# Moving the steady-state V projection evacuation from the vector engine to the scalar engine, with its save accounting

A Trainium2 kernel in raw Bass, reviewed for correctness before it was run.

## The reference

~~~python
import numpy as np
import jax
import jax.numpy as jnp
def _softmax(x, axis=-1):
    return jax.nn.softmax(x, axis=axis)
def _gelu(x):
    return jax.nn.gelu(x, approximate=True)
def _silu(x):
    return jax.nn.silu(x)
def _sigmoid(x):
    return jax.nn.sigmoid(x)
def _layernorm(x, axis=-1, eps=1e-05):
    m = jnp.mean(x, axis=axis, keepdims=True)
    v = jnp.var(x, axis=axis, keepdims=True)
    return (x - m) / jnp.sqrt(v + eps)
def _scatter_add(tgt, idx, src, axis=0):
    return tgt.at[idx].add(src)
def _segment_sum(src, seg, n):
    return jax.ops.segment_sum(src, seg, n)
kernel_name = 'mk_xattn_seq_d1_seqx_r2_4d67ff'
def setup_inputs(seed: int=0):
    np.random.seed(seed)
    _w = jnp.asarray
    def _rec_inputs():
        import jax
        import jax.numpy as jnp
        _rk = jax.random.key(seed)
        x = -0.0002928 + 1 * jax.random.normal(jax.random.fold_in(_rk, 1), (8, 224, 512), jnp.float32)
        _lenS = 224 - jax.random.randint(jax.random.fold_in(_rk, 7), (8,), 0, max(1, 224 // 4) + 1, jnp.int32)
        _lenS2 = 750 - jax.random.randint(jax.random.fold_in(_rk, 8), (8,), 0, max(1, 750 // 4) + 1, jnp.int32)
        _ctx_1024P = jax.random.normal(jax.random.fold_in(_rk, 11), (8, 16, 512), jnp.float32)
        _ctx_1024c = jax.random.dirichlet(jax.random.fold_in(_rk, 511), 0.3 * jnp.ones((16,), jnp.float32), (8, 750))
        _ctx_1024t = jnp.einsum('bsk,bkd->bsd', _ctx_1024c, _ctx_1024P)
        _ctx_1024t = _ctx_1024t * jax.lax.rsqrt(jnp.mean(jnp.square(_ctx_1024t)) + 1e-12) * 0.953939
        ctx_1024 = -1.39393e-06 + 0.999914 * (_ctx_1024t + 0.3 * jax.random.normal(jax.random.fold_in(_rk, 611), (8, 750, 512), jnp.float32))
        return (x, ctx_1024)
    x, ctx_1024 = _rec_inputs()
    def _L0_xattn_setup():
        import jax, jax.numpy as jnp
        import numpy as np
        D_MODEL = 512
        HEADS = 16
        D_K = D_MODEL // HEADS
        key = jax.random.key(seed)
        ks = jax.random.split(key, 12)
        B, S = (2, 1024)
        s = 1.0 / np.sqrt(D_MODEL)
        return {'queries': jax.random.normal(ks[0], (B, S, D_MODEL), jnp.float32), 'keys': jax.random.normal(ks[1], (B, S, D_MODEL), jnp.float32), 'values': jax.random.normal(ks[2], (B, S, D_MODEL), jnp.float32), 'Wq': jax.random.normal(ks[3], (D_MODEL, D_MODEL), jnp.float32) * s, 'bq': jnp.zeros((D_MODEL,), jnp.float32), 'Wk': jax.random.normal(ks[4], (D_MODEL, D_MODEL), jnp.float32) * s, 'bk': jnp.zeros((D_MODEL,), jnp.float32), 'Wv': jax.random.normal(ks[5], (D_MODEL, D_MODEL), jnp.float32) * s, 'bv': jnp.zeros((D_MODEL,), jnp.float32), 'Wo': jax.random.normal(ks[6], (D_MODEL, D_MODEL), jnp.float32) * s, 'bo': jnp.zeros((D_MODEL,), jnp.float32), 'gamma': jnp.ones((D_MODEL,), jnp.float32), 'beta': jnp.zeros((D_MODEL,), jnp.float32)}
    _L0_xattn_all = _L0_xattn_setup()
    _L0_xattn_in = {k: v for k, v in _L0_xattn_all.items() if k in ('Wq', 'bq', 'Wk', 'bk', 'Wv', 'bv', 'Wo', 'bo', 'gamma', 'beta')}
    del _L0_xattn_all
    return {'x': x, 'ctx_1024': ctx_1024, 'L0_xattn_Wq': _L0_xattn_in['Wq'], 'L0_xattn_bq': _L0_xattn_in['bq'], 'L0_xattn_Wk': _L0_xattn_in['Wk'], 'L0_xattn_bk': _L0_xattn_in['bk'], 'L0_xattn_Wv': _L0_xattn_in['Wv'], 'L0_xattn_bv': _L0_xattn_in['bv'], 'L0_xattn_Wo': _L0_xattn_in['Wo'], 'L0_xattn_bo': _L0_xattn_in['bo'], 'L0_xattn_gamma': _L0_xattn_in['gamma'], 'L0_xattn_beta': _L0_xattn_in['beta']}
def reference(x, ctx_1024, L0_xattn_Wq, L0_xattn_bq, L0_xattn_Wk, L0_xattn_bk, L0_xattn_Wv, L0_xattn_bv, L0_xattn_Wo, L0_xattn_bo, L0_xattn_gamma, L0_xattn_beta):
    import jax
    import jax.numpy as jnp
    def _L0_xattn_ref(queries, keys, values, Wq, bq, Wk, bk, Wv, bv, Wo, bo, gamma, beta):
        import jax, jax.numpy as jnp
        import numpy as np
        D_MODEL = 512
        HEADS = 16
        D_K = D_MODEL // HEADS
        B, Nq, D = queries.shape
        Nk = keys.shape[1]
        q = (queries @ Wq.T + bq).reshape(B, Nq, HEADS, D_K).transpose(0, 2, 1, 3)
        k = (keys @ Wk.T + bk).reshape(B, Nk, HEADS, D_K).transpose(0, 2, 1, 3)
        v = (values @ Wv.T + bv).reshape(B, Nk, HEADS, D_K).transpose(0, 2, 1, 3)
        att = jnp.einsum('bhqd,bhkd->bhqk', q, k) / np.sqrt(D_K).astype(np.float32)
        att = jax.nn.softmax(att, axis=-1)
        out = jnp.einsum('bhqk,bhkd->bhqd', att, v)
        out = out.transpose(0, 2, 1, 3).reshape(B, Nq, HEADS * D_K)
        out = out @ Wo.T + bo
        out = queries + out
        mean = jnp.mean(out, axis=-1, keepdims=True)
        var = jnp.var(out, axis=-1, keepdims=True)
        out = (out - mean) / jnp.sqrt(var + 1e-05) * gamma + beta
        return out
    x = _L0_xattn_ref(x, ctx_1024, ctx_1024, L0_xattn_Wq, L0_xattn_bq, L0_xattn_Wk, L0_xattn_bk, L0_xattn_Wv, L0_xattn_bv, L0_xattn_Wo, L0_xattn_bo, L0_xattn_gamma, L0_xattn_beta)
    return x
_drawn_inputs = setup_inputs
def setup_inputs(seed=0):
    import zlib
    import numpy as np
    out = dict(_drawn_inputs(seed))
    spreads = {'L0_xattn_bq': (0.0, 0.422),
     'L0_xattn_bk': (0.0, 0.8),
     'L0_xattn_bv': (0.0, 0.1),
     'L0_xattn_bo': (0.0, 0.1),
     'L0_xattn_gamma': (1.0, 0.2),
     'L0_xattn_beta': (0.0, 0.1)}
    factors = {}
    for name, (base, spread) in spreads.items():
        noise = np.random.default_rng([zlib.crc32(name.encode()), seed]).standard_normal(out[name].shape)
        drawn = base * np.exp(spread * noise) if base else spread * noise
        out[name] = jnp.asarray(drawn.astype(out[name].dtype))
    for name, factor in factors.items():
        out[name] = (out[name] * factor).astype(out[name].dtype)
    return out
~~~

## The kernel before

This version passed the check below.

Parts that the change does not touch are left out, as marked.

~~~python
from contextlib import ExitStack
import concourse.bass as bass
from concourse import mybir
F32 = mybir.dt.float32
F16 = mybir.dt.float16
ALU = mybir.AluOpType
ACT = mybir.ActivationFunctionType
AX = mybir.AxisListType
WSCALE = 16.0
DMA = 16
def build(nc, x, ctx_tokens, Wq, bq, Wk, bk, Wv, bv, Wo, bo, gamma, beta, out):
    B, NQ, D = x.shape
    NK = ctx_tokens.shape[1]
    HEADS = 16
    DK = D // HEADS
    P = 128
    DT = D // P
    QP = NQ // 2
    KT = 6
    KP = NK // KT
    KH = NK // 2
    HG = P // DK
    UNITS = HEADS // HG
    UNIT = 2 * HG
    STEPS = UNIT * UNITS
    LAST = B - 1
    SCORE_SCALE = 1.0 / (WSCALE * WSCALE * float(DK) ** 0.5)
    SPLIT_ROWS = ((0, 0), (1, 0), (0, 1))
    STACK_ROWS = DK * len(SPLIT_ROWS)
    STACK_DMAS = 4
    CTX_PARTS = (slice(0, 112), slice(112, KP))
    BANK_COLS = 512
    RING = 2
    PIECES = 3 * HG
    WARM_UP = 8
    MAX_SCALE = 1024.0
    NU = B * UNITS
    VECTOR_HEADS = (HG * (NU - 1) - 2, HG * (NU - 1) - 1)
    assert QP * 2 == NQ and KP * KT == NK and UNITS % 2 == 0 and STACK_ROWS + HG <= P and KT == 6
    VISIT = 1
    OWN = {0: ("K", 2, 1), 3: ("K", 3, 1), 4: ("Q", 2), 5: ("V", 3), 7: ("V", 4), 8: ("Q", 3), 11: ("V", 5)}
    NEXT = {2: ("ctxT", 0), 6: ("ctxT", 1), 10: ("ctxT", 2), 12: ("xT", 0), 13: ("K", 0, 0), 14: ("ctxT", 3), 15: ("V", 0),
            16: ("ctxT", 4), 19: ("K", 1, 0), 20: ("ctxT", 5), 22: ("V", 1), 23: ("xT", 1), 24: ("K", 0, 1), 26: ("Q", 0),
            27: ("V", 2), 28: ("Q", 1), 29: ("K", 1, 1), 30: ("K", 2, 0), 31: ("K", 3, 0)}
    OUTPUT = {18: ("O", 0), 21: ("O", 1)}
    TASK_BANKS = 2
    VISIT_BANK = VISIT % TASK_BANKS
    EARLY_V = [t[1] for t in NEXT.values() if t[0] == "V"]
    assert OWN.keys() | NEXT.keys() | OUTPUT.keys() == {s for s in range(STEPS) if s % UNIT != VISIT} and UNIT % TASK_BANKS == 0
    assert not OWN.keys() & NEXT.keys() and not (OWN.keys() | NEXT.keys()) & OUTPUT.keys()
    O_STEPS = sorted(OUTPUT)
    STAGES = {**{("attend", k): (2, VISIT) for k in range(KT)}, "sum_keys": (2, VISIT), "copy": (2, 2), ("invert", 0): (2, 3),
              ("invert", 1): (2, 4), "scale": (2, 5), "high": (2, 6), "low": (2, 7)}
    TAIL = {NU - 2: {**{("attend", k): max(k, 1) for k in range(KT)}, "sum_keys": 5, "copy": 6, ("invert", 0): 7, ("invert", 1): 8,
                     "scale": 9, "high": 10, "low": 10},
            NU - 1: {"copy": 11, ("invert", 0): 12, ("invert", 1): 13, "scale": 14, "high": 15, "low": 16}}
    HIGH_STEP, LOW_STEP = STAGES["high"][1], STAGES["low"][1]
    LN_STEP = 3 * UNIT
    SUM_STEPS = ((1, 4, 0), (1, 5, 1), (1, 7, 2), (2, 0, 3))
    assert UNIT + LOW_STEP < O_STEPS[0] and O_STEPS[1] < 2 * UNIT + HIGH_STEP
    STEP_OF = {t: s for s, t in {**OWN, **NEXT, **OUTPUT}.items()}
    SPLIT_KINDS = ("ctxT", "xT", "K", "Q", "W")
    prologue = ([("xT", 0), ("xT", 1)] + [("ctxT", i) for i in range(3)] + [("W", "k", k) for k in range(DT)]
                + [("ctxT", i) for i in range(3, KT)] + [("K", 0, 0), ("W", "q", 0), ("W", "q", 1), ("K", 0, 1),
                   ("W", "q", 2), ("W", "q", 3), ("K", 1, 0), ("Q", 0), ("W", "v", 0), ("W", "v", 1), ("W", "v", 2), ("W", "v", 3),
                   ("K", 1, 1), ("W", "o", 0), ("W", "o", 1), ("W", "o", 2), ("W", "o", 3), ("Q", 1), ("K", 2, 0), ("V", 0), ("K", 3, 0), ("V", 1), ("V", 2)])
    PRO = len(prologue)
    PRO_BIASES = prologue.index(("K", 0, 0))
    def tasks_of(b):
        known = isinstance(b, int)
        found = dict(OWN) if not known or b < B else {}
        found.update(NEXT if not known or b < LAST else {})
        found.update(OUTPUT if not known or b > 0 else {})
        return found
    def is_last(u):
        return isinstance(u, int) and u == NU - 1
    def vector_sums(n):
        return isinstance(n, int) and n in VECTOR_HEADS
    def sums_on_gpsimd(n):
        return n - sum(i < n for i in VECTOR_HEADS) if isinstance(n, int) else n
    def has_next(b):
        return NEXT.items() <= tasks_of(b).items()
    def has_output(b):
        return OUTPUT.items() <= tasks_of(b).items()
    def iteration_tasks(b):
        found, splits = {}, 0
        for place, (s, t) in enumerate(sorted(tasks_of(b).items())):
            found[s] = (t, place, splits)
            splits += t[0] in SPLIT_KINDS
        return found
    def tasks_before(b):
        if isinstance(b, int):
            return PRO + sum(len(tasks_of(i)) for i in range(b))
        return PRO - len(OUTPUT) + (len(OWN) + len(NEXT) + len(OUTPUT)) * b
    def splits_before(b):
        return len([t for t in prologue if t[0] in SPLIT_KINDS]) + len([t for t in {**OWN, **NEXT}.values() if t[0] in SPLIT_KINDS]) * b
    def inputs_of(t):
        if t not in NEXT.values() or t[0] not in "KQV":
            return []
        if t[0] == "V":
            return [("ctxT", t[1])]
        return [("xT", 0), ("xT", 1)] if t[0] == "Q" else [("ctxT", i) for i in range(3 * t[2], 3 * t[2] + 3)]
    def batch_of(t, s, b):
        return b - 1 if s in OUTPUT else b + 1 if s in NEXT else b
    def saved_by(b, step):
        found = sorted(tasks_of(b))
        if step < 0:
            return -1 if step == -2 and not (isinstance(b, int) and b == 0) else 0
        return sum(s <= step for s in found)
    with ExitStack() as stack:
        def sb(name, shape, dt=F32):
            return stack.enter_context(nc.sbuf_tensor(name, shape, dt))
        def psum(name, shape):
            return stack.enter_context(nc.psum_tensor(name, shape, F32))
        def sem(name):
            return stack.enter_context(nc.semaphore(name))
# ... lines 117 to 122 left out
        PRO_BANKS = len(pro_banks)
        SUMS = 256
# ... lines 125 to 129 left out
        KQ = NK + NQ
# ... lines 131 to 148 left out
        mean_var = sb("mean_var", [P, 2, 2])
        var_eps = sb("var_eps", [P, 2])
        rstd = sb("rstd", [P, 2])
        eps = sb("eps", [P, 1])
        minus_half = sb("minus_half", [P, 1])
        bias_rows = y[0:3 * DT, 0, 0:P]
        bias16 = {w: sb(f"b{w}16", [P, DT]) for w in "qkv"}
        rows = {n: sb(f"{n}_row", [P, D]) for n in ("gamma", "beta", "bo")}
        ident = sb("ident", [P, P])
        ctx_loaded, x_loaded = [sem(f"ctx_loaded{i}") for i in range(2)], sem("x_loaded")
        w_loaded = {w: sem(f"w{w}_loaded") for w in "qkvo"}
        bias_loaded, rows_loaded, bias_turned = sem("bias_loaded"), sem("rows_loaded"), sem("bias_turned")
        resid_loaded = sem("resid_loaded")
        stacked = [[sem(f"stacked{g}_{h}") for h in range(HG)] for g in range(UNITS)]
        stored = sem("stored")
        scores_ready, maxima_turned, scoresT_ready = sem("scores_ready"), sem("maxima_turned"), sem("scoresT_ready")
        task_ready, attn_ready, sums_ready = sem("task_ready"), sem("attn_ready"), sem("sums_ready")
        maxima_saved, probs_ready, attn_copied = sem("maxima_saved"), sem("probs_ready"), sem("attn_copied")
        high_saved, attn_high_saved = sem("high_saved"), sem("attn_high_saved")
        top_ready, task_saved = sem("top_ready"), sem("task_saved")
        top_zero = sem("top_zero")
        recip_ready, attn_scaled, attn_low_saved = sem("recip_ready"), sem("attn_scaled"), sem("attn_low_saved")
        last_sums_ready, last_scaled, last_ready = sem("last_sums_ready"), sem("last_scaled"), sem("last_ready")
        stats_ready, mean_ready, centered, bias_ready = sem("stats_ready"), sem("mean_ready"), sem("centered"), sem("bias_ready")
        ones_ready, ident_zero, ident_ready = sem("ones_ready"), sem("ident_zero"), sem("ident_ready")
        pick_zero, pick_ready = sem("pick_zero"), sem("pick_ready")
        pair_sums_ready, two_sums_ready, head_sums_ready = sem("pair_sums_ready"), sem("two_sums_ready"), sem("head_sums_ready")
        const_ready, resid_ready, var_eps_ready, rstd_ready = sem("const_ready"), sem("resid_ready"), sem("var_eps_ready"), sem("rstd_ready")
        y_scaled, y_ready = sem("y_scaled"), sem("y_ready")
        def need(eng, s, value):
            if not isinstance(value, int) or value > 0:
                eng.wait_ge(s, value)
        def dram(t, b):
            return t[b] if isinstance(b, int) else t[bass.ds(b, 1)].rearrange("a t d -> (a t) d")
        def batches(eng, iteration):
            iteration(0, 0)
            with eng.Fori(0, (LAST - 2) // 2) as pair:
# ... lines 186 to 189 left out
        def unit_before(b, g, back):
            u = UNITS * b + g - back
            return u if not isinstance(u, int) or 0 <= u < NU else None
        def due(stage, b, s):
            if isinstance(b, int) and b == B:
                return [(u, u % UNITS) for u in TAIL if TAIL[u].get(stage) == s]
            back, at = STAGES[stage]
            u = unit_before(b, s // UNIT, back)
            return [(u, (s // UNIT - back) % UNITS)] if s % UNIT == at and u is not None else []
        def head_and_tiles(u, piece):
            if is_last(u):
                return piece % HG, piece // HG
            return piece // 3, piece % 3
        def has_step(b, s):
            return not isinstance(b, int) or 0 <= STEPS * b + s < STEPS * B
        def task_bank(b, s):
            return ps_task[:, O_STEPS.index(s) if isinstance(b, int) and b == B else s % TASK_BANKS]
        def to_save(b, s):
            at, of = (s - 1, b) if s else (STEPS - 1, b - 1)
            if isinstance(of, int) and of < 0 or at not in tasks_of(of):
                return None
            t, place, splits = iteration_tasks(of)[at]
            return t, tasks_before(of) + place, splits_before(of) + splits, task_bank(of, at), batch_of(t, at, of), at in NEXT
        def visit_before(b, s):
            if isinstance(b, int) and b == B:
                return NU - 2
            at = s - TASK_BANKS
            tasks = tasks_of(b)
            while at >= 0 and at not in tasks and at % UNIT != VISIT:
                at -= TASK_BANKS
            return unit_before(b, at // UNIT, 2) if at >= 0 and at % UNIT == VISIT else None
        def pieces_of(s):
            i = s % UNIT
            return (2 * i - 4, 2 * i - 3) if i >= 2 else ()
        def split_views(t, bank, part):
            kind = t[0]
            if kind == "ctxT":
                i = t[1]
                return ctxT[:, part, :, KP * i:KP * i + KP], bank[:, 0:DT * KP].rearrange("p (k t) -> p k t", k=DT), None
            if kind == "xT":
                i = t[1]
                return xT[:, part, :, QP * i:QP * i + QP], bank[:, 0:DT * QP].rearrange("p (k t) -> p k t", k=DT), None
            if kind == "W":
                return wT[t[1]][:, part, t[2], :], bank[:, :], None
            g = t[1]
            if kind == "K":
# ... lines 236 to 239 left out
        def _(sp):
            def load_ctx(b, half):
                tokens = dram(ctx_tokens, b).rearrange("(k p) d -> p k d", p=KP)
                tiles = slice(KT // 2 * half, KT // 2 * half + KT // 2)
                for part in CTX_PARTS:
# ... lines 245 to 271 left out
            load_w("o", Wo)
            sp.wait_ge(task_saved, prologue.index(("Q", 0)) + 1)
            fill_stack(0)
            for half in range(2):
                load_ctx(1, half)
            load_x(1)
            for name, v in (("gamma", gamma), ("beta", beta), ("bo", bo)):
                sp.dma_start(rows[name][0:QP], v.partition_broadcast(QP)).then_inc(rows_loaded, DMA)
            sp.wait_ge(task_saved, prologue.index(("Q", 1)) + 1)
            fill_stack(1)
            load_resid(0)
            def iteration(b, parity):
                tasks = iteration_tasks(b)
                before = tasks_before(b)
# ... lines 286 to 297 left out
                if 0 in tasks:
                    for g in (2, 3):
                        sp.wait_ge(task_saved, after(("K", g, 1), ("Q", g)))
                        fill_stack(g)
                if more_loads:
# ... lines 303 to 308 left out
                if has_next(b):
                    sp.wait_ge(task_saved, after(("K", 0, 0), ("K", 0, 1), ("Q", 0)))
                    fill_stack(0)
                if has_output(b):
                    store_half(1)
                if has_next(b):
                    sp.wait_ge(task_saved, after(("K", 1, 0), ("K", 1, 1), ("Q", 1)))
                    fill_stack(1)
                if has_output(b) and has_step(b, 0):
# ... lines 318 to 322 left out
        def _(pe):
# ... lines 324 to 382 left out
            def scores_keymajor(u, g, piece):
                h, j = head_and_tiles(u, piece)
                if piece == 0:
                    pe.wait_ge(maxima_saved, u + 1)
                elif piece == 1:
                    need(pe, probs_ready, PIECES * u)
                else:
                    pe.wait_ge(probs_ready, PIECES * u + piece - 1)
                for i in range(2):
                    k = 2 * j + i
                    last = nc.tensor.matmul(ps_scoresT[0:KP, piece % 2, NQ * i:NQ * i + NQ],
                                            stacks[:, g, h, KP * k:KP * k + KP], stacks[:, g, h, Qc],
                                            start=True, stop=True)
                last.then_inc(scoresT_ready, 1)
            def attend(u, g, k, batch, of_batch):
                if k == 0:
                    pe.wait_ge(probs_ready, PIECES * (u + 1))
                if g == 0 and k not in EARLY_V:
                    place = next(place for t, place, _ in iteration_tasks(batch).values() if t == ("V", k))
                    pe.wait_ge(task_saved, tasks_before(batch) + place + 1)
                for h in range(HG):
                    c = DK * h
                    last = nc.tensor.matmul(ps_attn[c:c + DK, 0:NQ], v[of_batch][0:KP, k, P * g + c:P * g + c + DK],
                                            probsT[0:KP, g % 2, h, k, :], start=(k == 0), stop=(k == KT - 1),
                                            tile_position=(0, c))
                last.then_inc(attn_ready, 1)
            def attend_last(k):
                u, g = NU - 1, UNITS - 1
                pe.wait_ge(probs_ready, PIECES * u + HG * (k // 2 + 1))
                for bank, signal in ((0, attn_ready), (1, sums_ready)):
                    for h in range(HG):
                        c = DK * h
                        last = nc.tensor.matmul(ps_scores[c:c + DK, 0, BANK_COLS * bank:BANK_COLS * bank + NQ],
                                                v[LAST % 2][0:KP, k, P * g + c:P * g + c + DK] if bank == 0 else ones[0:KP, :],
                                                probsT[0:KP, g % 2, h, k, :], start=(k == 0), stop=(k == KT - 1),
                                                tile_position=(0, c))
                    if bank == 0 or k == KT - 1:
                        last.then_inc(signal, 1)
            def sum_keys(u, g):
                pe.wait_ge(head_sums_ready, sums_on_gpsimd(HG * (u + 1)))
                if isinstance(u, int):
                    need(pe, last_sums_ready, sum(n < HG * (u + 1) for n in VECTOR_HEADS))
                for h in range(HG):
                    c = DK * h
                    last = nc.tensor.matmul(ps_attn[c:c + DK, SUMS:SUMS + NQ], ones[0:KP, :], head_sums[0:KP, g % 2, h, :],
                                            start=True, stop=True, tile_position=(0, c))
                last.then_inc(sums_ready, 1)
            pe.wait_ge(ident_ready, 1)
            for _ in range(WARM_UP):
                nc.tensor.matmul(ps_scoresT[:, 0, 0:P], ident[:], ident[:], start=True, stop=True)
            for n, t in enumerate(prologue):
                if n >= PRO_BANKS:
                    pe.wait_ge(task_saved, n - PRO_BANKS + 1)
                if n == PRO_BIASES:
                    pe.wait_ge(bias_loaded, 3 * DMA)
                    nc.tensor.transpose(ps_scoresT[:, 0, 0:3 * DT], bias_rows[:], ident[0:3 * DT, 0:3 * DT]).then_inc(bias_turned, 1)
                if t[0] in "KQ":
                    own = [("xT", 1)] if t[0] == "Q" else [("ctxT", 3 * t[2] + 2)]
                    pe.wait_ge(task_saved, max(prologue.index(i) for i in own + [("W", t[0].lower(), DT - 1)]) + 1)
                task(t, n, pro_banks[n % PRO_BANKS], 0)
            pe.wait_ge(task_saved, max(n for n in range(PRO) if n % PRO_BANKS < len(score_banks)) + 1)
            pe.wait_ge(pick_ready, 1)
            pe.wait_ge(ones_ready, 1)
            scores(0, 0)
            def iteration(b, parity):
                tasks = iteration_tasks(b)
                before = tasks_before(b)
                for s in range(STEPS):
# ... lines 451 to 453 left out
                    u = unit_before(b, g, 1)
                    if u is not None:
                        if s % UNIT == 0:
                            turn_maxima(u, (g - 1) % UNITS)
                        for piece in pieces_of(s):
                            scores_keymajor(u, (g - 1) % UNITS, piece)
                    if due(("attend", 0), b, s) and not (isinstance(b, int) and b == B):
                        pe.wait_ge(task_saved, before + saved_by(b, s - TASK_BANKS))
                    for k in range(KT):
                        for u, g_u in due(("attend", k), b, s):
                            attend(u, g_u, k, b if g >= 2 else b - 1, parity if g >= 2 else 1 - parity)
                    for u, g_u in due("sum_keys", b, s):
                        sum_keys(u, g_u)
# ... lines 467 to 470 left out
                    if s in tasks:
                        t, place, _ = tasks[s]
                        pe.wait_ge(task_saved, before + max([saved_by(b, s - TASK_BANKS)] + [tasks[STEP_OF[i]][1] + 1 for i in inputs_of(t)]))
                        visited = visit_before(b, s)
                        if visited is not None:
                            pe.wait_ge(attn_copied, visited + 1)
                        if isinstance(b, int) and b == B:
                            project_output(t[1], task_bank(b, s), [UNITS - 1], b - 1).then_inc(task_ready, 1)
                        else:
                            task(t, before + place, task_bank(b, s), batch_of(t, s, b))
                    if isinstance(b, int) and b == B and s == 2 * UNIT - 1:
                        pe.wait_ge(task_saved, before)
                        pe.wait_ge(attn_copied, NU - 1)
                        for at, (t, _, _) in tasks.items():
                            project_output(t[1], task_bank(b, at), range(UNITS - 1), b - 1)
            batches(pe, iteration)
        @block.scalar
        def _(act):
            def high_part(t, n, bank):
                if t[0] not in SPLIT_KINDS:
                    return
                act.wait_ge(task_ready, n + 1)
                dst, src, b16 = split_views(t, bank, 0)
                if b16 is not None:
                    nc.scalar.activation(dst, src, ACT.Identity, bias=b16).then_inc(high_saved, 1)
                else:
                    nc.scalar.activation(dst, src, ACT.Copy, scale=WSCALE if t[0] == "W" else 1.0).then_inc(high_saved, 1)
            def save_maxima(u, g):
                act.wait_ge(maxima_turned, u + 1)
                nc.scalar.activation(stacks[STACK_ROWS:STACK_ROWS + HG, g, :, Qc],
                                     ps_scoresT[0:HG, 0:1, 0:NQ].broadcast_to([HG, HG, NQ]),
                                     ACT.Copy, scale=1.0 / MAX_SCALE).then_inc(maxima_saved, 1)
            def exp(u, g, piece):
                h, j = head_and_tiles(u, piece)
                act.wait_ge(scoresT_ready, PIECES * u + piece + 1)
                if piece == 0:
                    need(act, attn_ready, KT * (u - 1))
                    need(act, pair_sums_ready, HG * (u - 1))
                nc.scalar.activation(probsT[0:KP, g % 2, h, 2 * j:2 * j + 2, :].rearrange("p k q -> p (k q)"),
                                     ps_scoresT[0:KP, piece % 2, 0:2 * NQ], ACT.Exp, scale=SCORE_SCALE).then_inc(probs_ready, 1)
            def copy_attn(u):
                act.wait_ge(sums_ready, u + 1)
                need(act, attn_scaled, u)
                source = (ps_attn if not is_last(u) else ps_scores[:, 0]).rearrange("p (a q) -> p a q", a=2)
                nc.scalar.copy(attn_sums[:], source[:, :, 0:NQ]).then_inc(attn_copied, 1)
            def attn_high(u, g, task_n):
                act.wait_ge(attn_scaled, u + 1)
                if task_n is not None:
                    act.wait_ge(task_ready, task_n)
                nc.scalar.activation(attn_parts[:, 0, g, :], attn[:], ACT.Identity,
                                     bias=bias16["v"][:, g:g + 1]).then_inc(attn_high_saved, 1)
            for n, t in enumerate(prologue):
                if n == PRO_BIASES:
                    act.wait_ge(bias_ready, 3)
                high_part(t, n, pro_banks[n % PRO_BANKS])
            def iteration(b, parity):
                tasks = iteration_tasks(b)
                before = tasks_before(b)
                for s in range(STEPS):
                    g = s // UNIT
                    saved = to_save(b, s)
                    if saved is not None:
                        t, n, _, bank, _, _ = saved
                        high_part(t, n, bank)
                    for u, _ in due("copy", b, s):
                        copy_attn(u)
                    u = unit_before(b, g, 1)
                    if u is not None:
                        if s % UNIT == 0:
                            save_maxima(u, (g - 1) % UNITS)
                        for piece in pieces_of(s):
                            exp(u, (g - 1) % UNITS, piece)
                    for u, g_u in due("high", b, s):
                        after_o = before + tasks[O_STEPS[1]][1] + 1 if g_u == 0 and has_output(b) else None
                        attn_high(u, g_u, after_o)
            batches(act, iteration)
        @block.vector
        def _(dve):
            def save_task(t, n, splits, bank, batch, parity):
                kind = t[0]
                if kind in SPLIT_KINDS:
                    dst, src, b16 = split_views(t, bank, 1)
                    high = split_views(t, bank, 0)[0]
                    dve.wait_ge(high_saved, splits + 1)
                    if kind == "W":
                        nc.vector.scalar_tensor_tensor(dst, src, WSCALE, high, ALU.mult, ALU.subtract).then_inc(task_saved, 1)
                    elif b16 is not None:
                        nc.vector.scalar_tensor_tensor(dst, src, b16, high, ALU.add, ALU.subtract).then_inc(task_saved, 1)
                    else:
                        nc.vector.tensor_tensor(dst, src, high, ALU.subtract).then_inc(task_saved, 1)
                elif kind == "V":
                    dve.wait_ge(task_ready, n + 1)
                    nc.vector.tensor_copy(v[parity][0:KP, t[1]], bank[0:KP, :]).then_inc(task_saved, 1)
                else:
                    q = t[1]
                    dve.wait_ge(task_ready, n + 1)
                    if q == 0:
                        dve.wait_ge(resid_ready, 2 * (batch + 1))
                    nc.vector.scalar_tensor_tensor(y[0:QP, q], bank[0:QP, :], 1.0 / (WSCALE * WSCALE), resid[0:QP, q],
                                                   ALU.mult, ALU.add).then_inc(task_saved, 1)
                    dve.wait_ge(task_saved, n + 1)
                    nc.vector.bn_stats(stats[0:QP, q], y[0:QP, q]).then_inc(stats_ready, 1)
            def mean_of(q):
                nc.vector.bn_aggr(mean_var[0:QP, q], stats[0:QP, q]).then_inc(mean_ready, 1)
            def center(q, batch):
                dve.wait_ge(rstd_ready, 2 * batch + q + 1)
                nc.vector.tensor_scalar(y[0:QP, q], y[0:QP, q], mean_var[0:QP, q, 0:1], rstd[0:QP, q:q + 1],
                                        ALU.subtract, ALU.mult).then_inc(centered, 1)
            def gamma_beta(q, batch):
                dve.wait_ge(centered, 2 * batch + q + 1)
                nc.vector.tensor_tensor(y[0:QP, q], y[0:QP, q], rows["gamma"][0:QP], ALU.mult).then_inc(last_scaled, 1)
                dve.wait_ge(last_scaled, 1)
                nc.vector.tensor_tensor(y[0:QP, q], y[0:QP, q], rows["beta"][0:QP], ALU.add).then_inc(last_ready, 1)
            def row_max(s, T, unit):
                g, h, q = s // UNIT, s % UNIT // 2, s % 2
                if s % UNIT == 0:
                    need(dve, maxima_turned, unit - 1)
                dve.wait_ge(scores_ready, T + 1)
                nc.vector.tensor_reduce(top[0:QP, g % 2, HG * q + h:HG * q + h + 1], ps_scores[0:QP, s % RING, 0:NK],
                                        AX.X, ALU.max).then_inc(top_ready, 1)
            def invert_sums(u, half):
                cols = slice(QP * half, QP * half + QP)
                dve.wait_ge(attn_copied, u + 1)
                nc.vector.reciprocal(recip[:, cols], attn_sums[:, 1, cols]).then_inc(recip_ready, 1)
            def scale_attn(u):
                need(dve, attn_high_saved, u)
                need(dve, attn_low_saved, u)
                dve.wait_ge(recip_ready, 2 * (u + 1))
                nc.vector.tensor_tensor(attn[:], attn_sums[:, 0], recip[:], ALU.mult).then_inc(attn_scaled, 1)
            def sum_head(u, g, h):
                dve.wait_ge(probs_ready, PIECES * u + 3 * h + 3)
                nc.vector.tensor_reduce(head_sums[0:KP, g % 2, h, :], probsT[0:KP, g % 2, h].rearrange("p k q -> p q k"),
                                        AX.X, ALU.add).then_inc(last_sums_ready, 1)
            def attn_low(u, g):
                dve.wait_ge(attn_high_saved, u + 1)
                nc.vector.scalar_tensor_tensor(attn_parts[:, 1, g, :], attn[:], bias16["v"][:, g:g + 1],
                                               attn_parts[:, 0, g, :], ALU.add, ALU.subtract).then_inc(attn_low_saved, 1)
            nc.vector.memset(top[:], 0.0).then_inc(top_zero, 1)
            splits = 0
            for n, t in enumerate(prologue):
                if n == PRO_BIASES:
                    dve.wait_ge(bias_turned, 1)
                    for i, w in enumerate("kqv"):
                        nc.vector.tensor_scalar(bias16[w][:], ps_scoresT[:, 0, DT * i:DT * i + DT], WSCALE, None,
                                                ALU.mult).then_inc(bias_ready, 1)
                    dve.wait_ge(bias_ready, 3)
                save_task(t, n, splits, pro_banks[n % PRO_BANKS], 0, 0)
                splits += t[0] in SPLIT_KINDS
            dve.wait_ge(top_zero, 1)
            row_max(0, 0, 0)
            def iteration(b, parity):
                tasks = iteration_tasks(b)
                before = tasks_before(b)
                for s in range(STEPS):
                    T = STEPS * b + s
                    g = s // UNIT
                    if has_output(b) and s - 2 in O_STEPS:
                        dve.wait_ge(stats_ready, 2 * (b - 1) + O_STEPS.index(s - 2) + 1)
                    saved = to_save(b, s)
                    if saved is not None and saved[0][0] == "V":
                        t, n, splits, bank, batch, of_next = saved
                        save_task(t, n, splits, bank, batch, 1 - parity if of_next and s else parity)
                    if has_step(b, s + 1):
                        row_max((s + 1) % STEPS, T + 1, UNITS * b + (s + 1) // UNIT)
                    if has_output(b) and s - 2 in O_STEPS:
                        mean_of(O_STEPS.index(s - 2))
                    if saved is not None and saved[0][0] != "V":
                        t, n, splits, bank, batch, of_next = saved
                        save_task(t, n, splits, bank, batch, parity)
                    for back, i, h in SUM_STEPS:
                        u = unit_before(b, g, back)
                        if u is not None and s % UNIT == i and vector_sums(HG * u + h):
                            sum_head(u, (g - back) % UNITS, h)
                    for half in range(2):
                        for u, _ in due(("invert", half), b, s):
                            invert_sums(u, half)
                    for u, _ in due("scale", b, s):
                        scale_attn(u)
                    for u, g_u in due("low", b, s):
                        attn_low(u, g_u)
                    last = isinstance(b, int) and b == B
                    wait_for_rstd = 4 if last else 3
                    if has_output(b) and s - wait_for_rstd in O_STEPS:
                        center(O_STEPS.index(s - wait_for_rstd), b - 1)
                        if last and s - wait_for_rstd == O_STEPS[1]:
                            dve.wait_ge(rows_loaded, 3 * DMA)
                            gamma_beta(1, b - 1)
            batches(dve, iteration)
        @block.gpsimd
        def _(pool):
# ... lines 661 to 676 left out
            def sum_head(u, g, h):
                n = sums_on_gpsimd(HG * u + h)
                pool.wait_ge(probs_ready, PIECES * u + 3 * h + 3)
                need(pool, head_sums_ready, n)
                nc.gpsimd.tensor_tensor(pair_sums[0:KP], probsT[0:KP, g % 2, h, 0:3, :], probsT[0:KP, g % 2, h, 3:6, :],
                                        ALU.add).then_inc(pair_sums_ready, 1)
                if h == 0:
                    need(pool, sums_ready, u - 1)
                pool.wait_ge(pair_sums_ready, n + 1)
                nc.gpsimd.tensor_tensor(head_sums[0:KP, g % 2, h, :], pair_sums[0:KP, 0], pair_sums[0:KP, 1],
                                        ALU.add).then_inc(two_sums_ready, 1)
                pool.wait_ge(two_sums_ready, n + 1)
                nc.gpsimd.tensor_tensor(head_sums[0:KP, g % 2, h, :], head_sums[0:KP, g % 2, h, :], pair_sums[0:KP, 2],
                                        ALU.add).then_inc(head_sums_ready, 1)
            def add_bo(q, batch):
# ... lines 692 to 705 left out
            pool.wait_ge(rows_loaded, 3 * DMA)
            def iteration(b, parity):
                for s in range(STEPS):
                    g = s // UNIT
                    for back, i, h in SUM_STEPS:
                        u = unit_before(b, g, back)
                        if u is not None and s % UNIT == i and not vector_sums(HG * u + h) and not is_last(u):
                            sum_head(u, (g - back) % UNITS, h)
                    if has_output(b):
# ... lines 715 to 720 left out
                        for q in range(1 if last else 2):
                            at = O_STEPS[q] + 4 if last else LN_STEP + 2 * q
                            if s == at:
                                times_gamma(q, b - 1)
                            if s == at + 1:
                                plus_beta(q, b - 1)
            batches(pool, iteration)
_INS = ["x", "ctx_1024", "L0_xattn_Wq", "L0_xattn_bq", "L0_xattn_Wk", "L0_xattn_bk", "L0_xattn_Wv", "L0_xattn_bv",
        "L0_xattn_Wo", "L0_xattn_bo", "L0_xattn_gamma", "L0_xattn_beta"]
def kernel(**inputs):
    import numpy as np
    import concourse.bacc as bacc
    from concourse.bass_utils import run_bass_kernel_spmd
    nc = bacc.Bacc("TRN2", target_bir_lowering=False, num_devices=1)
    arrays, args = {}, []
    for name in _INS:
        a = np.ascontiguousarray(inputs[name])
        arrays[f"in_{name}"] = a
        args.append(nc.dram_tensor(f"in_{name}", a.shape, mybir.dt.from_np(a.dtype), kind="ExternalInput").ap())
    result = nc.dram_tensor("out_y", inputs["x"].shape, F32, kind="ExternalOutput").ap()
# ... lines 741 to 744 left out
~~~

## The change

The vector engine is heavily loaded in the batch loop, so the PSUM-to-SBUF copy of each V tile there moves to the scalar engine, signalled by a new semaphore `v_saved`. The vector engine still owns the running count `task_saved`: for a V task it waits for the scalar copy and then adds one with `sem_inc`. Consumers on the tensor and sync engines therefore keep their wait values. The prologue's V copies stay on the vector engine, and V saves now sit after `row_max`, like every other kind of task.

~~~diff
--- before.py
+++ after.py
@@ -58,8 +58,9 @@
     LN_STEP = 3 * UNIT
     SUM_STEPS = ((1, 4, 0), (1, 5, 1), (1, 7, 2), (2, 0, 3))
     assert UNIT + LOW_STEP < O_STEPS[0] and O_STEPS[1] < 2 * UNIT + HIGH_STEP
     STEP_OF = {t: s for s, t in {**OWN, **NEXT, **OUTPUT}.items()}
+    V_A_BATCH = sum(t[0] == "V" for t in (*OWN.values(), *NEXT.values()))
     SPLIT_KINDS = ("ctxT", "xT", "K", "Q", "W")
     prologue = ([("xT", 0), ("xT", 1)] + [("ctxT", i) for i in range(3)] + [("W", "k", k) for k in range(DT)]
                 + [("ctxT", i) for i in range(3, KT)] + [("K", 0, 0), ("W", "q", 0), ("W", "q", 1), ("K", 0, 1),
                    ("W", "q", 2), ("W", "q", 3), ("K", 1, 0), ("Q", 0), ("W", "v", 0), ("W", "v", 1), ("W", "v", 2), ("W", "v", 3),
@@ -163,9 +164,9 @@
         stored = sem("stored")
         scores_ready, maxima_turned, scoresT_ready = sem("scores_ready"), sem("maxima_turned"), sem("scoresT_ready")
         task_ready, attn_ready, sums_ready = sem("task_ready"), sem("attn_ready"), sem("sums_ready")
         maxima_saved, probs_ready, attn_copied = sem("maxima_saved"), sem("probs_ready"), sem("attn_copied")
-        high_saved, attn_high_saved = sem("high_saved"), sem("attn_high_saved")
+        high_saved, attn_high_saved, v_saved = sem("high_saved"), sem("attn_high_saved"), sem("v_saved")
         top_ready, task_saved = sem("top_ready"), sem("task_saved")
         top_zero = sem("top_zero")
         recip_ready, attn_scaled, attn_low_saved = sem("recip_ready"), sem("attn_scaled"), sem("attn_low_saved")
         last_sums_ready, last_scaled, last_ready = sem("last_sums_ready"), sem("last_scaled"), sem("last_ready")
@@ -485,12 +486,15 @@
                             project_output(t[1], task_bank(b, at), range(UNITS - 1), b - 1)
             batches(pe, iteration)
         @block.scalar
         def _(act):
-            def high_part(t, n, bank):
-                if t[0] not in SPLIT_KINDS:
+            def high_part(t, n, bank, parity=0, copy_v=False):
+                if t[0] == "O" or t[0] == "V" and not copy_v:
                     return
                 act.wait_ge(task_ready, n + 1)
+                if t[0] == "V":
+                    nc.scalar.copy(v[parity][0:KP, t[1]], bank[0:KP, :]).then_inc(v_saved, 1)
+                    return
                 dst, src, b16 = split_views(t, bank, 0)
                 if b16 is not None:
                     nc.scalar.activation(dst, src, ACT.Identity, bias=b16).then_inc(high_saved, 1)
                 else:
@@ -529,10 +533,10 @@
                 for s in range(STEPS):
                     g = s // UNIT
                     saved = to_save(b, s)
                     if saved is not None:
-                        t, n, _, bank, _, _ = saved
-                        high_part(t, n, bank)
+                        t, n, _, bank, _, of_next = saved
+                        high_part(t, n, bank, 1 - parity if of_next and s else parity, True)
                     for u, _ in due("copy", b, s):
                         copy_attn(u)
                     u = unit_before(b, g, 1)
                     if u is not None:
@@ -545,9 +549,9 @@
                         attn_high(u, g_u, after_o)
             batches(act, iteration)
         @block.vector
         def _(dve):
-            def save_task(t, n, splits, bank, batch, parity):
+            def save_task(t, n, splits, bank, batch, parity, v_copied=None):
                 kind = t[0]
                 if kind in SPLIT_KINDS:
                     dst, src, b16 = split_views(t, bank, 1)
                     high = split_views(t, bank, 0)[0]
@@ -557,8 +561,11 @@
                     elif b16 is not None:
                         nc.vector.scalar_tensor_tensor(dst, src, b16, high, ALU.add, ALU.subtract).then_inc(task_saved, 1)
                     else:
                         nc.vector.tensor_tensor(dst, src, high, ALU.subtract).then_inc(task_saved, 1)
+                elif v_copied is not None:
+                    dve.wait_ge(v_saved, v_copied)
+                    dve.sem_inc(task_saved, 1)
                 elif kind == "V":
                     dve.wait_ge(task_ready, n + 1)
                     nc.vector.tensor_copy(v[parity][0:KP, t[1]], bank[0:KP, :]).then_inc(task_saved, 1)
                 else:
@@ -617,8 +624,11 @@
                 save_task(t, n, splits, pro_banks[n % PRO_BANKS], 0, 0)
                 splits += t[0] in SPLIT_KINDS
             dve.wait_ge(top_zero, 1)
             row_max(0, 0, 0)
+            def v_copies(b, s):
+                done = sum(t[0] == "V" for at, t in tasks_of(b).items() if at < s)
+                return V_A_BATCH * b + done
             def iteration(b, parity):
                 tasks = iteration_tasks(b)
                 before = tasks_before(b)
                 for s in range(STEPS):
@@ -626,18 +636,16 @@
                     g = s // UNIT
                     if has_output(b) and s - 2 in O_STEPS:
                         dve.wait_ge(stats_ready, 2 * (b - 1) + O_STEPS.index(s - 2) + 1)
                     saved = to_save(b, s)
-                    if saved is not None and saved[0][0] == "V":
-                        t, n, splits, bank, batch, of_next = saved
-                        save_task(t, n, splits, bank, batch, 1 - parity if of_next and s else parity)
                     if has_step(b, s + 1):
                         row_max((s + 1) % STEPS, T + 1, UNITS * b + (s + 1) // UNIT)
                     if has_output(b) and s - 2 in O_STEPS:
                         mean_of(O_STEPS.index(s - 2))
-                    if saved is not None and saved[0][0] != "V":
+                    if saved is not None:
                         t, n, splits, bank, batch, of_next = saved
-                        save_task(t, n, splits, bank, batch, parity)
+                        v_copied = None if t[0] != "V" else v_copies(b, s)
+                        save_task(t, n, splits, bank, batch, parity, v_copied)
                     for back, i, h in SUM_STEPS:
                         u = unit_before(b, g, back)
                         if u is not None and s % UNIT == i and vector_sums(HG * u + h):
                             sum_head(u, (g - back) % UNITS, h)
~~~

## The check

The check is the build for the chip, then a run in the instruction-level simulator with its race detector on. The run must end, and the outputs must be finite and agree with the reference within bounds. The ways it can end:

A. it passes
B. a data race: two accesses to the same memory (SBUF, PSUM or DRAM) that nothing orders, a PSUM bank conflict among them
C. a semaphore race: a wait that different increments can meet, or an increment or clear that is not ordered with a wait and can change what the wait sees
D. deadlock or hang: instructions wait on each other for ever, whether the build finds the cycle, the simulator stops, or the run times out
E. NaN or inf turns up in an output or on the way
F. wrong values: finite, but they differ from the reference by more than the check allows
G. a read of memory that was never written or still holds another tile's data, or an access out of bounds
H. the build refuses the kernel: no space, an operand or instruction that the hardware rules do not allow, or a check of the builder such as low-precision accumulation
I. the chip stops the program with an error

## The review, before the run

**`task_saved` increments (highest risk).** Before the change, every increment was attached to a vector datapath instruction, so they completed in program order. For V the increment is now `dve.wait_ge(v_saved, v_copied)` followed by `dve.sem_inc(task_saved, 1)`, which is a sequencer operation. The Trainium skill's PSUM page says the sequencer waits only for earlier instructions to be dispatched, not completed. The order against the previous task's save must therefore come from some wait.

Batch 0 in numbers: the prologue has 35 tasks. K(2,1), ctxT0, K(3,1), Q2 and V3 sit at steps 0, 2, 3, 4 and 5.
- Q2's save should raise `task_saved` from 38 to 39, and V3's `sem_inc` from 39 to 40.
- PE issues V3 at step 5 after waiting for `before + saved_by(b, 3)` = 38, so V3 does not depend on Q2's save.
- ACT runs Q2's high part, then copies V3 once `task_ready` allows. It never waits for Q2's low part on the vector engine.
- The vector engine issues Q2's `scalar_tensor_tensor`, then `row_max(7)`, then the wait on `v_saved` ≥ 1, then `sem_inc`. `row_max` waits on `scores_ready`; nothing visible ties that to Q2's save. No wait on `task_saved` stands between them.

The 39th increment can therefore be Q2's completion or V3's `sem_inc`. PE waits for 39 at step 6 before ctxT1 reuses bank 0, which Q2's save is reading. SP's wait for Q2 before `fill_stack(2)` is exposed in the same way.

The pattern repeats for V at steps 7, 11, 15 and 27, whose predecessors sit at 6, 10, 14 and 26. Only step 22 is covered, because O at 21 does `dve.wait_ge(task_saved, n + 1)` before `bn_stats`. The kernel's same-engine waits elsewhere, such as on `centered` and `recip_ready`, suggest that issue and completion are treated as separate.

**`v_saved` counts.** `V_A_BATCH` is 6: OWN at 5, 7 and 11, NEXT at 15, 22 and 27. `v_copies` counts tasks with `at < s`, so V3 waits for 1 and V2 for 6 in batch 0. Step 31 is K, so no V crosses a batch boundary. Batch 7 has only its three OWN copies. The prologue uses `copy_v=False` and adds nothing. Safe.

**`v` buffers.** ACT uses the same parity expression as the old vector code. The last attend of batch b-1 is at step 9 of batch b. The other buffer is rewritten only after the V0 matmul at step 15, through `task_ready`. Safe.

**V's own PSUM bank.** The copy signals `v_saved`, then the vector wait, then `task_saved`, then PE's `saved_by(b, s - TASK_BANKS)`. The V read itself is covered. The hole is the preceding task's read. Concurrent ACT and vector reads of tasks s and s-1 fall in different banks.

**Attend reads.** Early V tiles are covered by the wait before attend at step 17, and V3 to V5 by explicit waits. Both rest on `task_saved` being an ordered count.

**Deadlock.** ACT at step s waits for PE's task of step s-1, which needs saves only through s-3 and its inputs. PE's key-major scores need exps from earlier steps. `attn_high` at 6 needs the vector scale at 5. Moving the V save behind `row_max` matches the other kinds. No cycle found.

**Build and numerics.** Source and destination slices are unchanged, `nc.scalar.copy` is already used from PSUM, and one extra semaphore fits. The copy writes into the same `v` tensor. No new uninitialised read.

**Least trusted place:** `dve.sem_inc(task_saved, 1)`. It mixes a sequencer increment into a count otherwise made of datapath completions. It passes only if the checker orders that increment behind earlier vector completions.

A 0.33, B 0.07, C 0.51, D 0.02, E 0.005, F 0.015, G 0.01, H 0.035, I 0.005

Forecast: C.

## The result

The version failed with a semaphore race.

~~~text
SemaphoreRace: DVE (I-7252) increments semaphore 141:task_saved from 39 to 40 and is not ordered after SP (I-108)'s wait for it >= 39, which can be met by DVE (I-7248) (incremented it to 39) and also by this update: on hardware the wait may pass after either.
~~~

## The repair

A later version passed the same check. Against the failing version:

~~~diff
--- before.py
+++ after.py
@@ -558,18 +558,19 @@
                     dve.wait_ge(high_saved, splits + 1)
                     if kind == "W":
                         nc.vector.scalar_tensor_tensor(dst, src, WSCALE, high, ALU.mult, ALU.subtract).then_inc(task_saved, 1)
                     elif b16 is not None:
                         nc.vector.scalar_tensor_tensor(dst, src, b16, high, ALU.add, ALU.subtract).then_inc(task_saved, 1)
                     else:
                         nc.vector.tensor_tensor(dst, src, high, ALU.subtract).then_inc(task_saved, 1)
                 elif v_copied is not None:
                     dve.wait_ge(v_saved, v_copied)
+                    dve.wait_ge(task_saved, n)
                     dve.sem_inc(task_saved, 1)
                 elif kind == "V":
                     dve.wait_ge(task_ready, n + 1)
                     nc.vector.tensor_copy(v[parity][0:KP, t[1]], bank[0:KP, :]).then_inc(task_saved, 1)
                 else:
                     q = t[1]
                     dve.wait_ge(task_ready, n + 1)
                     if q == 0:
                         dve.wait_ge(resid_ready, 2 * (batch + 1))
~~~

## Why

**The lines.** The new branch of `save_task` runs `dve.wait_ge(v_saved, v_copied)` and then `dve.sem_inc(task_saved, 1)`. Every other increment of `task_saved` in the printed code is attached to a vector datapath instruction and comes when that instruction completes. Before the change the V increment did too, through `nc.vector.tensor_copy(...).then_inc(task_saved, 1)`, and that version passed. The new increment has no datapath work behind it, and its only wait is on a scalar-engine semaphore.

**The count.** The prologue has 35 tasks. Batch 0 then saves K(2,1), ctxT 0, K(3,1), Q 2 and V 3, from steps 0, 2, 3, 4 and 5. Their increments should bring `task_saved` to 36, 37, 38, 39 and 40. So "from 39 to 40" is V 3's `sem_inc`, and the update to 39 is Q 2's `scalar_tensor_tensor`.

In the vector stream Q 2's save comes at step 5. At step 6 follow the wait of `row_max`, its `tensor_reduce`, the wait on `v_saved` and the `sem_inc`. That is four instructions after the save, which fits I-7248 and I-7252 if each wait counts as one instruction.

**What fails to order them.** V 3's chain runs from PE to ACT to the vector engine.
- At step 5 PE waits for `before + saved_by(b, s - TASK_BANKS)`, which is 38. It does not need Q 2's save.
- ACT issues Q 2's high part before it copies V 3, but it does not wait for Q 2's low part.
- The vector engine waits for that copy and increments. Between Q 2's save and the `sem_inc` it has no wait for that save to complete.

The `sem_inc` may therefore be the update that takes the count from 38 to 39. SP's wait for 39 fits `after(("K", g, 1), ("Q", g))` with `g` equal to 2, ahead of `fill_stack(g)`. The definition of `after` is among the omitted lines. That wait could pass on V 3's increment while Q 2's low part is still being written. This is the ambiguity that the message states.

PE's wait at step 6, before ctxT 1 takes Q 2's bank, also asks for 39 and is open in the same way. The tool named only the SP wait.

**The repair.** Its single line, `dve.wait_ge(task_saved, n)`, removes the fault. For V 3, `n` is 35 + 4 = 39, so the sequencer holds the increment until Q 2's completion has brought the count to 39. SP's wait can then first be met only by Q 2's save.

The line adds the missing order, so it cures the race and does not merely silence the check. It cannot deadlock on its own: the `n` earlier increments all come from the same engine and precede it in code order. It stands in the common branch, so it also covers the V tasks at steps 7, 11, 15 and 27, whose predecessors lie one step earlier in every batch that has the `NEXT` tasks.

The repair leaves the parity of the `v` buffer, the `v_saved` counts and the move of the V save behind `row_max` as they were. They are not the cause.

**Not settled.** The message gives one finding, so whether the other V steps would have been reported is not shown. What `fill_stack(2)` would have read too early is not visible either.

## On a chip

It could do harm. The Trainium skill's PSUM page says that the sequencer waits only for the dispatch of earlier engine instructions, so the bare increment may fire while Q 2's save is in flight, and SP may then start filling a stack from unfinished data, or PE may write the PSUM bank that the save is still reading. Whether the timing would ever allow it, with a `tensor_reduce` dispatched and an ACT copy completed in between, is not shown by any run.

## The review in hindsight

The review forecast C and named the cause. The deciding step was asking what orders the `sem_inc` behind Q 2's save. It counted 38, 39 and 40, and saw that PE's wait of 38 leaves Q 2's save out of V 3's chain. It also named SP's wait before `fill_stack(2)`, which fits the wait in the message.

One supporting reason is incomplete. The review says step 22 is covered "because O at 21 does `dve.wait_ge(task_saved, n + 1)`". Batch 0 has no output tasks, so there the predecessor is ctxT 5 at step 20. Step 22 is still covered in that batch, but by PE's own wait: `saved_by(b, s - TASK_BANKS)` includes step 20, so V 1's matmul already follows that save. The conclusion stands.

## What to carry to other kernels

When a counted semaphore loses a datapath increment and gains a standalone `sem_inc`, treat the new increment as coming from another producer, even on the same engine. Find the wait that orders it behind the increment just before it in the count; a wait on some other engine's semaphore counts only if that chain includes the earlier completion. If there is none, one remedy is to wait for the semaphore's own previous value before adding to it, as the passing version does; check that no later increment can bring the count to that value first.
